# A change to a kernel

A Trainium2 kernel in raw Bass. Each change is traced through the code before it is run; then its result is given, and at the end why.

## The inputs

From the reference program:

~~~python
kernel_name = 'mk_adaln_ffn_d2_seqx_r8_590d56'
~~~

The reference program's inputs, by name, type and shape:

~~~text
x: float32 [16, 128, 256]
cond_2048: float32 [16, 256]
L0_cond_Wq: float32 [128, 128]
L0_cond_Wo: float32 [128, 128]
L0_ffn_lut: float32 [16]
L0_ffn_gate_idx: int32 [688, 256]
L0_ffn_up_idx: int32 [688, 256]
L0_ffn_down_idx: int32 [256, 688]
L1_cond_W_emb: float32 [256, 512]
L1_cond_b_emb: float32 [512]
L1_cond_g_norm: float32 [256]
L1_cond_W_qkv: float32 [256, 768]
L1_cond_g_q: float32 [16]
L1_cond_g_k: float32 [16]
L1_cond_W_out: float32 [256, 256]
L1_ffn_Wr: float32 [256, 4]
L1_ffn_br: float32 [4]
L1_ffn_Wg: float32 [4, 256, 1024]
L1_ffn_Wu: float32 [4, 256, 1024]
L1_ffn_Wd: float32 [4, 1024, 256]
~~~

## The kernel

This version passes the check below. Parts that the changes do not touch are left out, as marked.

~~~python
from contextlib import ExitStack
import numpy as np
import concourse.bass as bass
from concourse import mybir
F32 = mybir.dt.float32
BF16 = mybir.dt.bfloat16
I32 = mybir.dt.int32
ALU = mybir.AluOpType
ACT = mybir.ActivationFunctionType
AX = mybir.AxisListType
P = 128
B, D, T = 16, 128, 256
KT = T // P
H0, DK0 = 8, 16
PAIRS = H0 // 2
# ... lines 16 to 19 left out
LUT = 16
H1, DK1 = 16, 16
EPS = 1e-6
E, FF = 4, 1024
# ... lines 24 to 29 left out
REST = ROW - T
# ... lines 31 to 33 left out
LG = 8
LPC = 512 // (2 * LG)
LCOLS = LPC * LG
LUSED = 2 * GCOLS + MT * T
# ... lines 38 to 44 stand in the diff
NEWTON = 3
C_V = C_ROWS + SLOTS
C_G = C_V + 1
C_R = C_G + LG
C_T = C_R + P
C_BV = C_T + 1
C_N = C_BV + B
def constants():
    c = np.zeros((P, C_N), np.float32)
# ... lines 54 to 62 stand in the diff
    c[:, C_G:C_G + LG] = p[:, None] // LUT == np.arange(LG)
    c[:, C_R:C_R + P] = np.arange(P)
    c[:, C_T] = p
# ... lines 66 to 72 stand in the diff
        def sem(name):
            return ctx.enter_context(nc.semaphore(name))
        PA, PB, PC, PD = (ctx.enter_context(nc.psum_tensor(n, [P, 1024], F32)) for n in ("PA", "PB", "PC", "PD"))
        cst = sb("cst", [P, C_N])
        ident = cst[:, C_ID:C_ID + P]
        identb = sb("identb", [P, P], BF16)
        ones = sb("ones", [P, P])
        ck = sb("ck", [P, KT, B])
# ... lines 81 to 84 left out
        def f32(*shape):
            n = int(np.prod(shape))
            v = arena[:, at[0]:at[0] + n]
            at[0] += n
            return v
# ... lines 90 to 95 left out
        all_hi, all_lo = w_parts[:, 0:3 * HALF], w_parts[:, 3 * HALF:6 * HALF]
        (wg_hi, wu_hi, wd_hi), (wg_lo, wu_lo, wd_lo) = ([v[:, k * HALF:(k + 1) * HALF] for k in range(3)]
                                                        for v in (all_hi, all_lo))
# ... lines 99 to 105 stand in the diff
        at_w0 = at[0]
        w0t = bf(2, WCOLS).rearrange("p (h c) -> p h c", h=2)
        w0_hi, w0_lo = w0t[:, 0, :], w0t[:, 1, :]
        idx = arena[:, at_w0:at_w0 + WCOLS].bitcast(I32)
        idxb = arena[:, at_c:at_c + WCOLS // 2].bitcast(BF16)
        at_lookup = at[0]
        hot = bf(2, LHOT).rearrange("p (a c) -> p a c", a=2)
# ... lines 113 to 117 left out
        def w0(w, which, kt, m):
# ... lines 119 to 127 left out
        def part(shape, dt=F32):
            n = int(np.prod(shape[1:])) * (1 if dt == F32 else 2) // (1 if dt == F32 else 4)
            v = small[:, small_at[0]:small_at[0] + n]
            small_at[0] += n
            assert small_at[0] <= SMALL
            if dt != F32:
                v = v.bitcast(dt)
            names = "abcd"[:len(shape) - 1]
            if len(names) == 1:
                return v
            return v.rearrange(f"p ({' '.join(names)}) -> p {' '.join(names)}", **dict(zip(names, shape[1:])))
        wq1 = sb("wq1", [P, P])
        wq3 = sb("wq3", [P, PAIRS, 2, 4, 16])
# ... lines 141 to 152 stand in the diff
        mcol = part([P, KT, PAIRS, P], BF16)
        probs = sb("probs", [P, 4, 1024])
        vu = sb("vu", [P, 2, KT, H0, HS])
        cq = part([P, 2 * T])
        cn = part([P, T])
# ... lines 158 to 164 stand in the diff
        small_at[0] = 0
        wemb = sb("wemb", [P, KT, 2 * T])
        bemb = sb("bemb", [P, 4])
        gnorm = sb("gnorm", [P, KT])
        gcol = sb("gcol", [P, KT, B])
        scol = sb("scol", [P, KT, B])
        wqkv = sb("wqkv", [P, KT, 3 * T])
        gqk = sb("gqk", [P, 2, DK1])
        gg = sb("gg", [P, DK1])
        gb = sb("gb", [P, 1])
        w2 = sb("w2", [P, KT, T + E])
        w2T = sb("w2T", [P, KT, T])
        wr = sb("wr", [P, KT, E])
        br = sb("br", [P, E])
# ... lines 179 to 188 left out
        qk = part([P, 2, H1, DK1])
# ... lines 190 to 203 left out
        ex = sb("ex", [P, B, E])
# ... lines 205 to 209 left out
        first = sb("first", [P, E])
        place = sb("place", [P, B, E])
        slotf = sb("slotf", [P, B])
        slot = sb("slot", [P, B], I32)
        tef = sb("tef", [P, SLOTS])
        te = sb("te", [P, SLOTS], I32)
        pad = wst[0:1, 2, 0:REST]
# ... lines 217 to 226 left out
        hT_hi, hT_lo = (probs[:, 2, n * 512:(n + 1) * 512].bitcast(BF16) for n in range(2))
        xT_hi, xT_lo = (probs[:, 3, n * T:(n + 1) * T].bitcast(BF16).rearrange("p (n t) -> p n t", n=2) for n in range(2))
        yo = probs[:, 3, 512:1024].rearrange("p (n t) -> p n t", n=2)
        S = {}
# ... lines 231 to 239 stand in the diff
            "ssq", "rstd", "nwx", "xr", "xt3", "xnT", "qkv", "sq", "raw", "mean", "ms", "nw", "qkn", "qg", "h4", "l4",
            "qT", "qTe", "kTe", "s3", "e3", "v1", "c3", "cq1", "rd3", "on", "oT", "t3", "te3", "lg",
            "wst00", "wst10", "wst20", "wst01", "wst11", "wst21", "wsh0", "wsh1", "wsl0", "wsl1", "wsl2",
            "rv", "r", "rx", "rp", "te", "slot", "rows", "asel", "bsel", "inv", "tokn",
            "xld0", "xld1", "res0", "res1", "tT", "th", "tl", "gu", "gs", "uu", "hm", "hT", "hTh", "hTl", "y", "yo", "so0", "so1")
# ... lines 245 to 288 stand in the diff
            def keep_tokens(b):
                sp.wait_ge(S["te3"], b + 1)
                sp.dma_start(tok_x[bass.ds(b * P, P), :], rows[:, bass.ds(b, 1), 0:T].rearrange("p b t -> p (b t)")
                             ).then_inc(S["kept"], 16)
            def weight_pieces(u, par):
                for n in range(3):
                    if not (isinstance(u, int) and u < 2):
                        sp.wait_ge(S[f"wsl{n}"], u - 1)
                    sp.dma_start(wst[:, n, par * SUB:(par + 1) * SUB], w_all[:, bass.ds(u * PIECE + n * SUB, SUB)]
                                 ).then_inc(S[f"wst{n}{par}"], 16)
# ... lines 299 to 309 left out
            sp.wait_ge(S["rows"], 1)
            sp.dma_start(tok_r[0:TOK, T:REST].rearrange("(b p) t -> p b t", p=P), rows[:, :, 2 * T:ROW], allow_slow_non_contiguous=True).then_inc(S["wkept"], 16)
        @block.gpsimd
        def _(pool):
            nc.gpsimd.memset(ones[:], 1.0).then_inc(S["ones"], 1)
            nc.gpsimd.memset(wz[:], 0.0).then_inc(S["ones"], 1)
            nc.gpsimd.memset(pad, 0.0).then_inc(S["ones"], 1)
            def context_parts(b):
                pool.wait_ge(S["c"], b + 1)
                o = bass.ds(b * P, P)
                c32 = c_out.rearrange("p (k t) -> p k t", k=KT)
                nc.gpsimd.tensor_tensor(c_hi[:, :, o], c32, wz[:].unsqueeze(2).broadcast_to([P, KT, P]), ALU.add
# ... lines 322 to 375 stand in the diff
            pool.dma_start(tok_x[TOK:TOK + 1, :], pad[:, 0:T]).then_inc(S["pad"], 16)
            pool.dma_start(tok_r[TOK:TOK + 1, :], pad).then_inc(S["pad"], 16)
            pool.wait_ge(S["x1"], B)
            def weight_high(u, par):
# ... lines 380 to 382 left out
                pool.dma_start(all_hi[:, o], w_all[:, o]).then_inc(S[f"wsh{par}"], 16)
# ... lines 384 to 388 left out
            def gather_in(j):
                if j >= 2:
                    pool.wait_ge(S["tT"], j - 1)
                pool.indirect_dma_start(xin[:, j % 2, :], None, tok_x,
                                        bass.IndirectOffsetOnAxis(ap=tokn[:, j:j + 1], axis=0)).then_inc(S[f"xld{j % 2}"], 16)
            def gather_rest(j):
                if j >= 2:
                    pool.wait_ge(S["yo"], j - 1)
                pool.indirect_dma_start(xres[:, j % 2, :], None, tok_r,
                                        bass.IndirectOffsetOnAxis(ap=tokn[:, j:j + 1], axis=0)).then_inc(S[f"res{j % 2}"], 16)
# ... lines 399 to 403 left out
            pool.wait_ge(S["pad"], 32)
            pool.wait_ge(S["kept"], 16 * B)
# ... lines 406 to 408 left out
            pool.wait_ge(S["keep"], 16)
            pool.wait_ge(S["wkept"], 16)
# ... lines 411 to 420 left out
                pool.wait_ge(S[f"so{j}"], 16 * ((SLOTS - j + 1) // 2))
        @block.scalar
# ... lines 423 to 445 stand in the diff
                    act.wait_ge(S["ctx"], b - 1)
                nc.scalar.copy(vu[:, par, :, :, 0:DK0], PD[:, 0:T].rearrange("p (k h d) -> p k h d", k=KT, h=H0)
                               ).then_inc(S["vu"], 1)
            def exps(b, c):
                unless_first(act, S["ctx"], b)
                for s in range(2):
                    act.wait_ge(S["st"], 8 * b + 2 * c + s + 1)
                    o = slice(s * 512, (s + 1) * 512)
                    nc.scalar.activation(probs[:, c, o], PC[:, o], ACT.Exp, scale=SCALE0).then_inc(S["ex"], 1)
            def context_out(b):
                act.wait_ge(S["wo"], b + 1)
                unless_first(act, S["cl"], b)
# ... lines 458 to 484 stand in the diff
                body(2 * u + 1, 1)
                body(2 * u + 2, 0)
            body(LAST, 1, after=False)
# ... lines 488 to 496 stand in the diff
            context_out(LAST)
            def sum_squares(b):
# ... lines 499 to 501 left out
                nc.scalar.activation(sqx[:].unsqueeze(1), rows[:, bass.ds(b, 1), T:2 * T], ACT.Square,
                                     scale=T ** -0.5, accum_out=ssq[:, bass.ds(b, 1)]).then_inc(S["ssq"], 1)
            def gate_chunk(c, before=True):
                for m in range(MT):
# ... lines 506 to 518 left out
                    nc.scalar.copy(h_hi[0:n, m, :], hf[0:n, m % 2, :]).then_inc(S["hh"], 1)
# ... lines 520 to 529 left out
            def modulated(b):
# ... lines 531 to 533 left out
                for kt in range(KT):
                    nc.scalar.activation(xnT[:, kt, :], PB[:, 512 + kt * P:512 + (kt + 1) * P], ACT.Identity,
                                         scale=gcol[:, kt, bass.ds(b, 1)], bias=scol[:, kt, bass.ds(b, 1)]).then_inc(S["xnT"], 1)
# ... lines 537 to 605 left out
            nc.scalar.activation(ex[:], ex[:], ACT.Exp).then_inc(S["rx"], 1)
            def x_high(j, par):
                act.wait_ge(S["tT"], j + 1)
                nc.scalar.copy(xT_hi[:, par, :], PD[:, 0:T]).then_inc(S["th"], 1)
            def gate(j):
                act.wait_ge(S["gu"], j + 1)
                unless_first(act, S["hm"], j)
                nc.scalar.activation(gs, PA[:], ACT.Silu).then_inc(S["gs"], 1)
            def h_high(j):
                act.wait_ge(S["hT"], j + 1)
                unless_first(act, S["y"], j)
                nc.scalar.copy(hT_hi, PC[:]).then_inc(S["hTh"], 1)
# ... lines 618 to 634 left out
        def _(pe):
            mm = nc.tensor.matmul
# ... lines 637 to 653 stand in the diff
                pe.wait_ge(S[f"xs{par}"], 16 * (half + 1))
                unless_first(pe, S["cq"], b)
                for kt in range(KT):
# ... lines 657 to 664 stand in the diff
                    ins = mm(PB[:, s * 512 + qt * T:s * 512 + (qt + 1) * T],
                             qs[r, par, c * T + qt * P:c * T + (qt + 1) * P], ks[r, par, c * T:(c + 1) * T],
                             start=True, stop=True)
                ins.then_inc(S["sa"], 1)
            def scores_T(b, par, c, s):
                pp, kt = c // KT, c % KT
                pe.wait_ge(S["q2"], b + 1)
                unless_first(pe, S["ex"], 8 * b + 2 * c + s - 1)
                r = slice(64 * s, 64 * s + 64)
                for n in range(2):
                    pr = 2 * pp + n
                    ins = mm(PC[:, s * 512 + n * T:s * 512 + (n + 1) * T],
# ... lines 677 to 702 stand in the diff
                for pr in range(PAIRS):
                    for qt in range(KT):
                        ins = pe.transpose(M[:, pr * T + qt * P:pr * T + (qt + 1) * P], mcol[:, qt, pr, :], identb[:])
# ... lines 706 to 714 stand in the diff
            for pr in range(PAIRS):
                project(0, 0, pr)
            for c in range(4):
# ... lines 718 to 739 stand in the diff
                body(2 * u + 1, 1, u)
                body(2 * u + 2, 0, u)
            body(LAST, 1, U - 1, after=False)
            for c in range(4):
                for s in range(2):
                    scores_T(LAST, 1, c, s)
# ... lines 746 to 756 stand in the diff
                pe.wait_ge(S["ex"], 8 * B)
                for m in range(4):
                    for kt in range(KT):
                        ins = mm(PC[:, m * B:(m + 1) * B], wemb[:, kt, m * P:(m + 1) * P], ck[:, kt, :],
# ... lines 761 to 768 left out
            pe.wait_ge(S["w0"], LCH)
            def chunk(c):
# ... lines 771 to 783 left out
                def down(m):
                    n = P if m < MT - 1 else MLAST
                    pe.wait_ge(S["hl"], MT * c + m + 1)
                    if m == 0 and isinstance(c, int):
                        pe.wait_ge(S["c"], B)
                        pe.wait_ge(S["gcol"], 4)
                        pe.wait_ge(S["w2"], 1)
# ... lines 791 to 828 left out
            def turn(b):
                for n, (src, done) in enumerate(((q4, "qTe"), (k4, "kTe"))):
                    pe.wait_ge(S["l4"], 2 * b + n + 1)
                    unless_first(pe, S[done], b)
                    bank = PC[:, n * 512:(n + 1) * 512].bitcast(BF16)
# ... lines 834 to 837 left out
            def scores1(b, c):
# ... lines 839 to 841 left out
                for s in range(2):
                    r = slice(64 * s, 64 * s + 64)
                    for n in range(4):
                        pr = 4 * c + n
# ... lines 846 to 962 left out
            down(SLOTS - 1, expert_of(SLOTS - 1))
        @block.vector
# ... lines 965 to 975 stand in the diff
            dve.wait_ge(S["cst"], 16)
# ... lines 977 to 1001 stand in the diff
                        dve.wait_ge(S["sa"], 8 * b + 2 * c + s + 1)
                        if c == s == 0:
                            unless_first(dve, S["mc"], 3 * b)
                        v.tensor_reduce(nmax[:, c, s, :], PB[:, s * 512:(s + 1) * 512].rearrange("p (a k) -> p a k", k=T),
                                        AX.X, ALU.max, negate=True).then_inc(S["max"], 1)
                        if before and 2 * c + s < 3:
                            normalise(b - 2, 2 * c + s + 1)
                dve.wait_ge(S["max"], 8 * b + 8)
                unless_first(dve, S["mt"], b)
                cols = mcol.rearrange("p q r (s m) -> p r s q m", s=2)
                v.tensor_copy(cols[:, :, :, :, 48], nmax[:]).then_inc(S["mc"], 1)
                dve.wait_ge(S["mc"], 3 * b + 1)
                v.tensor_tensor(cols[:, :, :, :, 49], nmax[:], cols[:, :, :, :, 48], ALU.subtract).then_inc(S["mc"], 1)
                v.tensor_copy(mcol[:, :, :, 50::64].rearrange("p q r s -> p q (r s)"),
                              nbig[:, :, bass.ds(b, 1)].broadcast_to([P, KT, 2 * PAIRS])).then_inc(S["mc"], 1)
            def add_max(b, par):
                dve.wait_ge(S["mt"], b + 1)
                v.tensor_tensor(qs[:, par, :], PD[:, 512:1024].bitcast(BF16), qs[:, par, :], ALU.add).then_inc(S["q2"], 1)
            def normalise(b, step):
                if step == 0:
                    dve.wait_ge(S["ctx"], b + 1)
                    v.transpose(cq, PD[:, 0:2 * T]).then_inc(S["cq"], 1)
                elif step == 1:
                    dve.wait_ge(S["cq"], b + 1)
                    v.reciprocal(rden[:], cq.rearrange("p (n d) -> p n d", d=HS)[:, :, DK0]).then_inc(S["rd"], 1)
                elif step == 2:
                    dve.wait_ge(S["rd"], b + 1)
                    v.tensor_tensor(cn.rearrange("p (n s d) -> p s n d", s=2, d=DK0),
                                    cq.rearrange("p (s n d) -> p s n d", s=2, d=HS)[:, :, :, 0:DK0],
                                    rden[:].rearrange("p (s n) -> p s n", s=2).unsqueeze(3).broadcast_to([P, 2, T // HS, DK0]),
                                    ALU.mult).then_inc(S["cn"], 1)
                else:
                    dve.wait_ge(S["cn"], b + 1)
                    unless_first(dve, S["wo"], b)
                    v.transpose(cT, cn).then_inc(S["ct"], 1)
            def body(i, par, half, before=True, after=True):
# ... lines 1038 to 1051 stand in the diff
            body(2, 0, 1)
            with dve.Fori(1, U - 1) as u:
                body(2 * u + 1, 1, u)
                body(2 * u + 2, 0, u + 1)
# ... lines 1056 to 1062 left out
            dve.wait_ge(S["small3"], 16 * 9)
# ... lines 1064 to 1068 left out
            v.tensor_tensor(gg[:], gqk[:, 0], gqk[:, 1], ALU.mult).then_inc(S["gg"], 1)
# ... lines 1070 to 1072 left out
            v.tensor_scalar(gb[:], gb[:], -(DK1 ** 0.5), None, ALU.mult).then_inc(S["gb"], 1)
            dve.wait_ge(S["emb"], 1)
            for kt in range(KT):
                v.tensor_scalar(gcol[:, kt, :], PC[:, kt * B:(kt + 1) * B], bemb[:, kt:kt + 1], 1.0, ALU.add, ALU.add
                                ).then_inc(S["gcol"], 1)
                v.tensor_scalar(scol[:, kt, :], PC[:, (KT + kt) * B:(KT + kt + 1) * B], bemb[:, KT + kt:KT + kt + 1], None,
                                ALU.add).then_inc(S["gcol"], 1)
            dve.wait_ge(S["gcol"], 4)
            for kt in range(KT):
                v.tensor_scalar(gcol[:, kt, :], gcol[:, kt, :], gnorm[:, kt:kt + 1], None, ALU.mult).then_inc(S["gcol"], 1)
            dve.wait_ge(S["w2r"], 1)
            v.tensor_copy(w2[:, :, T:T + E], PC[:, 512:512 + KT * E].rearrange("p (k e) -> p k e", k=KT)).then_inc(S["w2"], 1)
# ... lines 1085 to 1354 left out
def kernel(x, cond_2048, L0_cond_Wq, L0_cond_Wo, L0_ffn_lut, L0_ffn_gate_idx, L0_ffn_up_idx, L0_ffn_down_idx,
# ... lines 1356 to 1366 left out
    arrays = {
        "x": x, "cond": cond_2048, "condT": np.asarray(cond_2048).T.reshape(KT, P, B).transpose(1, 0, 2),
        "consts": constants(), "wqT": np.asarray(L0_cond_Wq).T, "woT": np.asarray(L0_cond_Wo).T,
        "lut": np.tile(np.asarray(L0_ffn_lut), LG).reshape(P, 1),
# ... lines 1371 to 1382 left out
    args = [nc.dram_tensor(k, a.shape, mybir.dt.from_np(a.dtype), kind="ExternalInput").ap() for k, a in arrays.items()]
    out = nc.dram_tensor("out", (TOK, T), F32, kind="ExternalOutput").ap()
# ... lines 1385 to 1390 stand in the diff
~~~

## The check

Each version is built for the chip and then run in the instruction-level simulator with its race detector on. The run must end, and the outputs must be finite and agree with the reference within bounds. A version can fail by a data race, a semaphore race, a deadlock, NaN or inf, wrong values, a read of memory that it has not written, or a refusal by the build. The simulator fills memory that was never written with NaN and refuses most reads of bytes that still belong to an earlier tile.

## Change 1, to the kernel above

~~~diff
--- before.py
+++ after.py
@@ -38,7 +38,7 @@
 LCH = -(-LUSED // LCOLS)
 WCOLS = LCH * LCOLS
 LHOT = LPC * P
-C_ID, C_TRI, C_SQ, C_SK, C_EV, C_ROWS = 0, P, 2 * P, 2 * P + 1, 2 * P + 2, 2 * P + 3
+C_ID, C_TRI, C_EV, C_ROWS = 0, P, 2 * P, 2 * P + 1
 HS = 32
 GROUP = P // HS
 RSQRT = 0x5f3759df
@@ -54,9 +54,7 @@
     p = np.arange(P)
     c[:, C_ID:C_ID + P] = np.eye(P)
     c[:, C_TRI:C_TRI + P] = p[:, None] < p[None, :]
-    slot, r = p % 64 // 16, p % 64
-    c[:, C_SQ] = np.where((slot == 2) | (r == 50), -1, 0)
-    c[:, C_SK] = np.where(slot == 1, -1, np.where((r == 48) | (r == 49), 1, 0))
+    r = p % 64
     c[:, C_EV] = (r == 48) | (r == 49)
     c[:, C_ROWS:C_ROWS + SLOTS] = np.arange(SLOTS)
     c[:, C_V] = p % LUT
@@ -66,7 +64,7 @@
     c[:, C_BV:C_BV + B] = P * (np.arange(B) - B)
     return c
 def program(nc, x, cond, condT, consts, wqT, woT, lut, idx_all, w_emb, b_emb, g_norm, w_qkv, g_q, g_k,
-            w_out, w_outT, w_r, b_r, w_all, out, tok_x, tok_r, idx_low):
+            w_out, w_outT, w_r, b_r, w_all, out, tok_x, tok_r, idx_low, absent_d):
     with ExitStack() as ctx:
         def sb(name, shape, dt=F32):
             return ctx.enter_context(nc.sbuf_tensor(name, shape, dt))
@@ -99,7 +97,7 @@
         PIECE = 3 * HALF // B
         SUB = PIECE // 3
         xall = f32(B, T).rearrange("p (b t) -> p b t", b=B)
-        mk = f32(B, T).rearrange("p (b t) -> p b t", b=B)
+        mk = f32(2, T).rearrange("p (b t) -> p b t", b=2)
         at_c = at[0]
         c_hi = bf(KT, TOK).rearrange("p (k t) -> p k t", k=KT)
         c_lo = bf(KT, TOK).rearrange("p (k t) -> p k t", k=KT)
@@ -141,12 +139,10 @@
         wo1 = sb("wo1", [P, P])
         lutc = sb("lutc", [P, 2])
         lutw = sb("lutw", [P, 2, LG], BF16)
-        absent_row = sb("absent_row", [1, P], BF16)
         nbig = sb("nbig", [P, KT, B])
         xs = part([P, 2, T])
         xm = part([P, 2, T])
-        absent = part([P, 2, T], BF16)
-        A = part([P, PAIRS * T], BF16)
+        low = part([P, PAIRS * T], BF16)
         qs = part([P, 2, PAIRS * T], BF16)
         ks = part([P, 2, PAIRS * T], BF16)
         nmax = sb("nmax", [P, PAIRS, 2, KT])
@@ -158,7 +154,8 @@
         wst = sb("wst", [P, 3, FF])
         rden = sb("rden", [P, 2 * T // HS])
         cT = wst[:, 2, ROW:ROW + T]
-        q32 = wst[:, 0, :]
+        present = wst[0:B, 0, 0:T]
+        absent = wst[0:B, 0, T:T + T // 2].bitcast(BF16)
         c_out = wst[:, 1, FF - T:FF]
         sil = wst[:, 0, :].rearrange("p (n t) -> p n t", n=2)
         hf = wst[:, 1, :].rearrange("p (n t) -> p n t", n=2)
@@ -231,9 +228,9 @@
         def new(*names):
             for n in names:
                 S[n] = sem("s_" + n)
-        new("x", "mk", "x_rest", "mk_rest", "cst", "ck", "wq", "lut", "small3", "wqkv", "idx", "idxc", "idxs", "hot0", "hot1", "pad", "keep", "kept", "wkept", "ones", "init", "wq3", "kprep",
+        new("x", "x_mid", "x_rest", "mk0", "mk1", "cond", "absent", "absd", "wo1", "cst", "ck", "wq", "lut", "small3", "wqkv", "idx", "idxc", "idxs", "hot0", "hot1", "pad", "keep", "kept", "wkept", "ones", "init", "wq3", "kprep",
             "lutl", "lutw", "onehot", "lmm", "w0",
-            "xm", "xs0", "xs1", "absent", "pq", "a", "q32", "qk", "kh", "kk", "sa", "max", "mc", "mt", "q2", "st", "ex", "v", "vu", "ctx", "cq", "rd", "cn", "ct",
+            "xm", "xs0", "xs1", "pq", "qa", "ka", "lo", "pt0", "pt1", "sa", "max", "mc", "mt", "q2", "st", "ex", "v", "vu", "ctx", "cq", "rd", "cn", "ct",
             "wo", "c", "ch", "cl",
             "g", "sil", "u", "hf", "hh", "hl", "dn", "x1",
             "w2a", "w2r", "w2", "emb", "gcol", "gg", "gb", "gmx",
@@ -245,44 +242,59 @@
         def unless_first(engine, semaphore, count):
             if not (isinstance(count, int) and count <= 0):
                 engine.wait_ge(semaphore, count)
+        def hot_rows(c):
+            return idx_low[:, bass.ds(c * LHOT, LHOT)].unsqueeze(1).broadcast_to([LG, LUT, LHOT])
         block = ctx.enter_context(nc.Block())
         LAST = B - 1
         U = B // 2
         @block.sync
         def _(sp):
-            first, rest = slice(0, 2), slice(2, B)
-            masks = cond.rearrange("(o b) t -> o b t", o=1).broadcast_to([P, B, T])
-            sp.dma_start(xall[:, first], x[first].rearrange("b d t -> d b t")).then_inc(S["x"], 16)
-            sp.dma_start(mk[:, first], masks[:, first]).then_inc(S["mk"], 16)
+            def load_x(b, par):
+                sp.dma_start(xs[:, par, :], x[bass.ds(b, 1)].rearrange("b d t -> d (b t)")).then_inc(S[f"xs{par}"], 16)
+            def load_mask(b, par):
+                if not (isinstance(b, int) and b < 2):
+                    sp.wait_ge(S["xm"], b - 1)
+                sp.dma_start(mk[:, par, :], cond[bass.ds(b, 1), :].broadcast_to([P, T])).then_inc(S[f"mk{par}"], 16)
+            def heads(t):
+                return t.rearrange("(s r) c -> s r c", s=2)
+            def patch(b, par, h):
+                o = slice(h * 512, (h + 1) * 512)
+                sp.wait_ge(S["ka"], 2 * b + h + 1)
+                sp.dma_start(heads(ks[:, par, o])[:, 50, :].rearrange("s (r t) -> s r t", t=T),
+                             absent_d[bass.ds(b, 1), :].unsqueeze(1).broadcast_to([2, 2, T])).then_inc(S[f"pt{h}"], 16)
+                sp.wait_ge(S["lo"], 2 * b + h + 1)
+                for t, r in ((qs, 32), (ks, 16)):
+                    sp.dma_start(heads(t[:, par, o])[:, r:r + 16, :], heads(low[:, o])[:, r:r + 16, :]).then_inc(S[f"pt{h}"], 16)
+            def patches(b, par):
+                patch(b, par, 0)
+                patch(b, par, 1)
+            def load_next(i, par, mask=True):
+                sp.wait_ge(S["v"], i)
+                load_x(i + 1, 1 - par)
+                if mask:
+                    load_mask(i + 3, 1 - par)
+                patches(i + 1, 1 - par)
+            sp.dma_start(xall[:, 0:2], x[0:2].rearrange("b d t -> d b t")).then_inc(S["x"], 16)
+            load_mask(0, 0)
             sp.dma_start(wq1[:], wqT).then_inc(S["wq"], 16)
             sp.dma_start(cst[:], consts).then_inc(S["cst"], 16)
-            sp.dma_start(idx, idx_all.rearrange("g (v c) -> (g v) c", v=LUT)).then_inc(S["idx"], 16)
-            sp.dma_start(wo1[:], woT).then_inc(S["wq"], 16)
-            sp.dma_start(xall[:, rest], x[rest].rearrange("b d t -> d b t")).then_inc(S["x_rest"], 16)
-            sp.dma_start(mk[:, rest], masks[:, rest]).then_inc(S["mk_rest"], 16)
-            def load_x(b, par):
-                sp.dma_start(xs[:, par, :], x[bass.ds(b, 1)].rearrange("b d t -> d (b t)")).then_inc(S[f"xs{par}"], 16)
-            def load_hot(i, par):
-                if not (isinstance(i, int) and i < 2):
-                    sp.wait_ge(S["lmm"], i - 1)
-                sp.dma_start(hot[:, par, :], idx_low[:, bass.ds(i * LHOT, LHOT)].unsqueeze(1).broadcast_to([LG, LUT, LHOT])
-                             ).then_inc(S[f"hot{par}"], 16)
-            def load_next(i, par):
-                sp.wait_ge(S["v"], i)
-                load_x(i + 1, 1 - par)
-                load_hot(i + 1, 1 - par)
+            load_mask(1, 1)
+            sp.dma_start(present, cond).then_inc(S["cond"], 16)
             load_x(0, 0)
             load_x(1, 1)
-            sp.wait_ge(S["idxc"], 1)
-            sp.dma_start(idx_low.rearrange("g (v c) -> (g v) c", v=LUT), idxb).then_inc(S["idxs"], 16)
-            sp.wait_ge(S["idxs"], 16)
-            load_hot(0, 0)
-            load_hot(1, 1)
-            with sp.Fori(1, U) as u:
+            sp.dma_start(xall[:, 2:4], x[2:4].rearrange("b d t -> d b t")).then_inc(S["x_mid"], 16)
+            sp.wait_ge(S["absent"], 1)
+            sp.dma_start(absent_d, absent).then_inc(S["absd"], 16)
+            load_mask(2, 0)
+            load_mask(3, 1)
+            sp.wait_ge(S["absd"], 16)
+            patches(0, 0)
+            patches(1, 1)
+            with sp.Fori(1, U - 1) as u:
                 load_next(2 * u - 1, 1)
                 load_next(2 * u, 0)
-            for i in range(B, LCH):
-                load_hot(i, i % 2)
+            load_next(LAST - 2, 1, mask=False)
+            load_next(LAST - 1, 0, mask=False)
             sp.wait_ge(S["x1"], B)
             sp.wait_ge(S["pad"], 32)
             sp.dma_start(tok_r[0:TOK, 0:T].rearrange("(b p) t -> p b t", p=P), rows[:, :, T:2 * T]).then_inc(S["keep"], 16)
@@ -322,54 +334,46 @@
                                         ).then_inc(S["ch"], 1)
                 pool.wait_ge(S["ch"], b + 1)
                 nc.gpsimd.tensor_tensor(c_lo[:, :, o], c32, c_hi[:, :, o], ALU.subtract).then_inc(S["cl"], 1)
-            def projected(b, par):
-                nc.gpsimd.tensor_tensor(xm[:, par, :].unsqueeze(1), xall[:, bass.ds(b, 1), :], mk[:, bass.ds(b, 1), :],
+            def projected(b, par, half):
+                pool.wait_ge(S[f"mk{par}"], 16 * half + 16)
+                nc.gpsimd.tensor_tensor(xm[:, par, :].unsqueeze(1), xall[:, bass.ds(b, 1), :], mk[:, par, :].unsqueeze(1),
                                         ALU.mult).then_inc(S["xm"], 1)
-                nc.gpsimd.tensor_tensor(absent[0:1, par, :].unsqueeze(1), ones[0:1, 0:1].unsqueeze(1).broadcast_to([1, 1, T]),
-                                        mk[0:1, bass.ds(b, 1), :], ALU.subtract).then_inc(S["xm"], 1)
-            def keys(b, par, n):
-                if n == 0 and not (isinstance(b, int) and b < 2):
-                    pool.wait_ge(S["st"], 8 * (b - 1))
-                o = slice(n * 512, (n + 1) * 512)
-                pool.wait_ge(S["a"], 2 * b + n + 1)
-                nc.gpsimd.tensor_tensor(ks[:, par, o], A[:, o], cst[:, C_SK:C_SK + 1].broadcast_to([P, 512]), ALU.mult
-                                        ).then_inc(S["kh"], 1)
-                pool.wait_ge(S["q32"], 2 * b + n + 1)
-                pool.wait_ge(S["kh"], 2 * b + n + 1)
-                nc.gpsimd.tensor_tensor(ks[:, par, o], ks[:, par, o], q32[:, o], ALU.add).then_inc(S["kk"], 1)
-            def body(i, par, before=True, after=2):
-                if after >= 2:
+            def body(i, par, half, before=True, after=True):
+                if after:
                     pool.wait_ge(S["pq"], 2 * i + 2)
-                    projected(i + 2, par)
-                if after >= 1:
-                    keys(i + 1, 1 - par, 0)
+                    projected(i + 2, par, half)
                 if before:
                     context_parts(i - 2)
-                if after >= 1:
-                    keys(i + 1, 1 - par, 1)
-            pool.wait_ge(S["ones"], 3)
             pool.wait_ge(S["x"], 16)
-            pool.wait_ge(S["mk"], 16)
-            projected(0, 0)
+            projected(0, 0, 0)
+            projected(1, 1, 0)
             nc.gpsimd.memset(vu[:], 1.0).then_inc(S["ones"], 1)
-            projected(1, 1)
-            pool.wait_ge(S["cst"], 16)
-            keys(0, 0, 0)
-            keys(0, 0, 1)
+            pool.wait_ge(S["idx"], 16)
+            nc.gpsimd.tensor_copy(idxb, idx).then_inc(S["idxc"], 1)
+            pool.wait_ge(S["idxc"], 1)
+            pool.dma_start(idx_low.rearrange("g (v c) -> (g v) c", v=LUT), idxb).then_inc(S["idxs"], 16)
+            pool.wait_ge(S["idxs"], 16)
+            for c in range(2):
+                pool.dma_start(hot[:, c, :], hot_rows(c)).then_inc(S[f"hot{c}"], 16)
+            pool.wait_ge(S["x_mid"], 16)
+            pool.wait_ge(S["pq"], 2)
+            projected(2, 0, 1)
+            body(1, 1, 1, before=False)
+            for dst, src in ((wemb[:], w_emb.rearrange("(k p) n -> p k n", p=P)), (bemb[:], b_emb), (gnorm[:], g_norm),
+                             (gqk[:, 0, :], g_q.broadcast_to([P, DK1])), (gqk[:, 1, :], g_k.broadcast_to([P, DK1])),
+                             (w2[:, :, 0:T], w_out.rearrange("(k p) n -> p k n", p=P)),
+                             (w2T[:], w_outT.rearrange("(k p) n -> p k n", p=P)),
+                             (wr[:], w_r.rearrange("(k p) n -> p k n", p=P)), (br[:], b_r.broadcast_to([P, E]))):
+                pool.dma_start(dst, src).then_inc(S["small3"], 16)
+            pool.dma_start(wqkv[:], w_qkv.rearrange("(k p) n -> p k n", p=P)).then_inc(S["wqkv"], 16)
             pool.wait_ge(S["x_rest"], 16)
-            pool.wait_ge(S["mk_rest"], 16)
-            projected(2, 0)
-            keys(1, 1, 0)
-            keys(1, 1, 1)
-            body(1, 1, before=False)
-            pool.wait_ge(S["idxs"], 16)
-            body(2, 0)
+            body(2, 0, 2)
             with pool.Fori(1, U - 2) as u:
-                body(2 * u + 1, 1)
-                body(2 * u + 2, 0)
-            body(LAST - 2, 1)
-            body(LAST - 1, 0, after=1)
-            body(LAST, 1, after=0)
+                body(2 * u + 1, 1, u + 1)
+                body(2 * u + 2, 0, u + 2)
+            body(LAST - 2, 1, U - 1)
+            body(LAST - 1, 0, 0, after=False)
+            body(LAST, 1, 0, after=False)
             context_parts(LAST - 1)
             context_parts(LAST)
             pool.wait_ge(S["ones"], 4)
@@ -423,23 +427,19 @@
         def _(act):
             act.dma_start(ck[:], condT).then_inc(S["ck"], 16)
             act.dma_start(lutc[:, 0:1], lut).then_inc(S["lut"], 16)
-            for dst, src in ((wemb[:], w_emb.rearrange("(k p) n -> p k n", p=P)), (bemb[:], b_emb), (gnorm[:], g_norm),
-                             (gqk[:, 0, :], g_q.broadcast_to([P, DK1])), (gqk[:, 1, :], g_k.broadcast_to([P, DK1])),
-                             (w2[:, :, 0:T], w_out.rearrange("(k p) n -> p k n", p=P)),
-                             (w2T[:], w_outT.rearrange("(k p) n -> p k n", p=P)),
-                             (wr[:], w_r.rearrange("(k p) n -> p k n", p=P)), (br[:], b_r.broadcast_to([P, E]))):
-                act.dma_start(dst, src).then_inc(S["small3"], 16)
-            act.dma_start(wqkv[:], w_qkv.rearrange("(k p) n -> p k n", p=P)).then_inc(S["wqkv"], 16)
+            act.dma_start(idx, idx_all.rearrange("g (v c) -> (g v) c", v=LUT)).then_inc(S["idx"], 16)
+            act.dma_start(wo1[:], woT).then_inc(S["wo1"], 16)
+            act.dma_start(xall[:, 4:B], x[4:B].rearrange("b d t -> d b t")).then_inc(S["x_rest"], 16)
             def fixed():
                 act.wait_ge(S["cst"], 16)
             fixed()
-            def round_q(b, n):
-                o = slice(n * 512, (n + 1) * 512)
-                act.wait_ge(S["pq"], 2 * b + n + 1)
-                unless_first(act, S["qk"], 2 * b)
-                unless_first(act, S["kk"], 2 * b)
-                nc.scalar.activation(A[:, o], PA[:, 0:512], ACT.Identity, bias=cst[:, C_EV:C_EV + 1]).then_inc(S["a"], 1)
-                nc.scalar.copy(q32[:, o], PA[:, 0:512]).then_inc(S["q32"], 1)
+            def stacks(b, par, h):
+                o = slice(h * 512, (h + 1) * 512)
+                act.wait_ge(S["pq"], 2 * b + h + 1)
+                if not (isinstance(b, int) and b < 2):
+                    act.wait_ge(S["st"], 8 * (b - 1))
+                nc.scalar.activation(ks[:, par, o], PA[:, o], ACT.Identity, bias=cst[:, C_EV:C_EV + 1]).then_inc(S["ka"], 1)
+                nc.scalar.copy(qs[:, par, o], PA[:, o]).then_inc(S["qa"], 1)
             def values(b, par):
                 act.wait_ge(S["v"], b + 1)
                 if not (isinstance(b, int) and b < 2):
@@ -458,27 +458,27 @@
                 nc.scalar.copy(c_out, PD[:, 512:512 + T]).then_inc(S["c"], 1)
             def looked_up(c):
                 act.wait_ge(S["lmm"], c + 1)
-                nc.scalar.copy(w0t[:, :, bass.ds(c * LCOLS, LCOLS)], PA[:, 512:1024].rearrange("p (h c) -> p h c", h=2)
+                nc.scalar.copy(w0t[:, :, bass.ds(c * LCOLS, LCOLS)], PD[:, 512:1024].rearrange("p (h c) -> p h c", h=2)
                                ).then_inc(S["w0"], 1)
-            act.wait_ge(S["idx"], 16)
-            nc.scalar.copy(idxb, idx).then_inc(S["idxc"], 1)
+            def load_hot(c, par):
+                act.dma_start(hot[:, par, :], hot_rows(c)).then_inc(S[f"hot{par}"], 16)
+            for b in range(2):
+                for h in range(2):
+                    stacks(b, b, h)
             act.wait_ge(S["ones"], 4)
-            for b in range(2):
-                for n in range(2):
-                    round_q(b, n)
             def body(i, par, before=True, after=True):
                 exps(i - 1, 0)
                 values(i - 1, 1 - par)
                 exps(i - 1, 1)
-                if after:
-                    round_q(i + 1, 0)
+                looked_up(i - 1)
+                load_hot(i + 1, 1 - par)
                 exps(i - 1, 2)
                 if before:
                     context_out(i - 2)
                 exps(i - 1, 3)
                 if after:
-                    round_q(i + 1, 1)
-                looked_up(i - 1)
+                    stacks(i + 1, 1 - par, 0)
+                    stacks(i + 1, 1 - par, 1)
             body(1, 1, before=False)
             body(2, 0)
             with act.Fori(1, U - 1) as u:
@@ -488,9 +488,9 @@
             exps(LAST, 0)
             values(LAST, 1)
             exps(LAST, 1)
+            looked_up(LAST)
+            exps(LAST, 2)
             context_out(LAST - 1)
-            looked_up(B - 1)
-            exps(LAST, 2)
             exps(LAST, 3)
             for c in range(B, LCH):
                 looked_up(c)
@@ -637,17 +637,13 @@
             pe.wait_ge(S["wq3"], 4)
             pe.wait_ge(S["cst"], 16)
             pe.wait_ge(S["init"], 2)
-            pe.wait_ge(S["absent"], 2)
-            pe.wait_ge(S["ones"], 4)
-            pe.wait_ge(S["wq"], 32)
+            pe.wait_ge(S["wq"], 16)
             def project(b, par, pr):
                 if pr == 0:
-                    pe.wait_ge(S["xm"], 2 * b + 2)
+                    pe.wait_ge(S["xm"], b + 1)
                 if pr % 2 == 0:
-                    unless_first(pe, S["q32"], 2 * b + pr // 2)
-                o = slice(pr % 2 * T, (pr % 2 + 1) * T)
-                mm(PA[:, o], wq3[:, pr].rearrange("p a b c -> p (a b c)"), xm[:, par, :], start=True, stop=False)
-                ins = mm(PA[:, o], absent_row[:], absent[0:1, par, :], start=False, stop=True)
+                    unless_first(pe, S["lo"], 2 * b + pr // 2 - 1)
+                ins = mm(PA[:, pr * T:(pr + 1) * T], wq3[:, pr].rearrange("p a b c -> p (a b c)"), xm[:, par, :], start=True, stop=True)
                 if pr % 2:
                     ins.then_inc(S["pq"], 1)
             def project_v(b, par, half):
@@ -657,8 +653,7 @@
                     ins = mm(PD[:, kt * P:(kt + 1) * P], xs[:, par, kt * P:(kt + 1) * P], wq1[:], start=True, stop=True)
                 ins.then_inc(S["v"], 1)
             def scores(b, par, c, s):
-                pe.wait_ge(S["qk"], 2 * b + 1 + c // 2)
-                pe.wait_ge(S["kk"], 2 * b + 1 + c // 2)
+                pe.wait_ge(S[f"pt{c // 2}"], 48 * b + 48)
                 unless_first(pe, S["max"], 8 * b + 2 * c + s - 1)
                 r = slice(64 * s, 64 * s + 64)
                 for qt in range(KT):
@@ -677,26 +672,29 @@
                              ks[r, par, pr * T + kt * P:pr * T + (kt + 1) * P], qs[r, par, pr * T:(pr + 1) * T],
                              start=True, stop=True)
                 ins.then_inc(S["st"], 1)
-            def contexts(b, par):
+            def contexts(b, par, s):
                 pe.wait_ge(S["vu"], b + 1)
                 pe.wait_ge(S["ex"], 8 * b + 8)
-                for s in range(2):
-                    for kt in range(KT):
-                        for pr in range(PAIRS):
-                            o = s * 512 + (pr % 2) * T
-                            ins = mm(PD[pr * HS:(pr + 1) * HS, s * T:(s + 1) * T], vu[:, par, kt, 2 * pr + s, :],
-                                     probs[:, (pr // 2) * KT + kt, o:o + T], start=(kt == 0), stop=(kt == KT - 1))
-                ins.then_inc(S["ctx"], 1)
+                for kt in range(KT):
+                    for pr in range(PAIRS):
+                        o = s * 512 + (pr % 2) * T
+                        ins = mm(PD[pr * HS:(pr + 1) * HS, s * T:(s + 1) * T], vu[:, par, kt, 2 * pr + s, :],
+                                 probs[:, (pr // 2) * KT + kt, o:o + T], start=(kt == 0), stop=(kt == KT - 1))
+                if s == 1:
+                    ins.then_inc(S["ctx"], 1)
             def look_up(c, par):
                 pe.wait_ge(S["onehot"], c + 1)
-                unless_first(pe, S["w0"], c)
-                bank = PA[:, 512:1024].rearrange("p (h c) -> p h c", h=2)
+                pe.wait_ge(S["q2"], min(c + 1, B) if isinstance(c, int) else c + 1)
+                if isinstance(c, int) and c >= B:
+                    pe.wait_ge(S["c"], LAST)
+                bank = PD[:, 512:1024].rearrange("p (h c) -> p h c", h=2)
                 for j in range(LPC):
                     ins = mm(bank[:, :, j * LG:(j + 1) * LG], hot[:, par, j * P:(j + 1) * P],
                              lutw[:].rearrange("p h g -> p (h g)"), start=True, stop=True)
                 ins.then_inc(S["lmm"], 1)
             def max_rows(b):
                 pe.wait_ge(S["mc"], 3 * b + 3)
+                unless_first(pe, S["w0"], b)
                 if not (isinstance(b, int) and b < 2):
                     pe.wait_ge(S["c"], b - 1)
                 M = PD[:, 512:1024].bitcast(BF16)
@@ -706,9 +704,7 @@
                 ins.then_inc(S["mt"], 1)
             def outputs0(b):
                 pe.wait_ge(S["ct"], b + 1)
-                pe.wait_ge(S["q2"], min(b + 2, B) if isinstance(b, int) else b + 2)
-                if isinstance(b, int) and b == LAST:
-                    pe.wait_ge(S["c"], LAST)
+                pe.wait_ge(S["w0"], LCH if isinstance(b, int) and b == LAST else b + 2)
                 for qt in range(KT):
                     ins = mm(PD[:, 512 + qt * P:512 + (qt + 1) * P], cT[:, qt * P:(qt + 1) * P], wo1[:], start=True, stop=True)
                 ins.then_inc(S["wo"], 1)
@@ -718,22 +714,27 @@
                 for s in range(2):
                     scores(0, 0, c, s)
                 project(1, 1, c)
+            pe.wait_ge(S["init"], 2)
             max_rows(0)
+            pe.wait_ge(S["ones"], 4)
             def body(i, par, half, before=True, after=True):
                 for c in range(4):
                     for s in range(2):
                         scores(i, par, c, s)
                         scores_T(i - 1, 1 - par, c, s)
-                    if after:
-                        project(i + 1, 1 - par, c)
                     if c == 0:
                         project_v(i - 1, 1 - par, half)
                     if c == 1:
                         look_up(i - 1, 1 - par)
                     if c == 2 and before:
                         outputs0(i - 2)
+                    if c >= 2 and after:
+                        project(i + 1, 1 - par, 2 * c - 4)
+                        project(i + 1, 1 - par, 2 * c - 3)
+                contexts(i - 1, 1 - par, 0)
                 max_rows(i)
-                contexts(i - 1, 1 - par)
+                contexts(i - 1, 1 - par, 1)
+            pe.wait_ge(S["wo1"], 16)
             body(1, 1, 0, before=False)
             body(2, 0, 0)
             with pe.Fori(1, U - 1) as u:
@@ -746,11 +747,12 @@
                 if c == 0:
                     project_v(LAST, 1, U - 1)
                 if c == 1:
+                    look_up(LAST, 1)
                     outputs0(LAST - 1)
-                    look_up(B - 1, (B - 1) % 2)
             for c in range(B, LCH):
                 look_up(c, c % 2)
-            contexts(LAST, 1)
+            contexts(LAST, 1, 0)
+            contexts(LAST, 1, 1)
             def norm_and_router():
                 pe.wait_ge(S["small3"], 16 * 9)
                 pe.wait_ge(S["ck"], 16)
@@ -965,11 +967,8 @@
         def _(dve):
             v = nc.vector
             v.memset(wq3[:], 0.0).then_inc(S["wq3"], 1)
-            v.memset(absent_row[:], 0.0).then_inc(S["absent"], 1)
             v.memset(mcol, 0.0).then_inc(S["init"], 1)
-            dve.wait_ge(S["absent"], 1)
-            v.memset(absent_row[:, 50::64], 1.0).then_inc(S["absent"], 1)
-            dve.wait_ge(S["wq"], 32)
+            dve.wait_ge(S["wq"], 16)
             dve.wait_ge(S["wq3"], 1)
             for s in range(3):
                 v.tensor_copy(wq3[:, :, :, s, :], wq1[:].rearrange("p (r a d) -> p r a d", r=PAIRS, a=2)).then_inc(S["wq3"], 1)
@@ -977,25 +976,25 @@
             v.tensor_copy(identb[:], ident).then_inc(S["init"], 1)
             dve.wait_ge(S["ck"], 16)
             v.tensor_scalar(nbig[:], ck[:], -NEG, None, ALU.mult).then_inc(S["kprep"], 1)
-            dve.wait_ge(S["lut"], 16)
-            v.tensor_copy(lutw[:, 0, 0:1], lutc[:, 0:1]).then_inc(S["lutl"], 1)
-            dve.wait_ge(S["lutl"], 1)
-            v.tensor_tensor(lutc[:, 1:2], lutc[:, 0:1], lutw[:, 0, 0:1], ALU.subtract).then_inc(S["lutl"], 1)
-            dve.wait_ge(S["lutl"], 2)
-            for h in range(2):
-                v.tensor_scalar(lutw[:, h, :], cst[:, C_G:C_G + LG], lutc[:, h:h + 1], None, ALU.mult).then_inc(S["lutw"], 1)
-            dve.wait_ge(S["kprep"], 1)
+            dve.wait_ge(S["cond"], 16)
+            v.tensor_scalar(absent, present, -1.0, 1.0, ALU.mult, ALU.add).then_inc(S["absent"], 1)
+            def table():
+                dve.wait_ge(S["lut"], 16)
+                v.tensor_copy(lutw[:, 0, 0:1], lutc[:, 0:1]).then_inc(S["lutl"], 1)
+                dve.wait_ge(S["lutl"], 1)
+                v.tensor_tensor(lutc[:, 1:2], lutc[:, 0:1], lutw[:, 0, 0:1], ALU.subtract).then_inc(S["lutl"], 1)
+                dve.wait_ge(S["lutl"], 2)
+                for h in range(2):
+                    v.tensor_scalar(lutw[:, h, :], cst[:, C_G:C_G + LG], lutc[:, h:h + 1], None, ALU.mult
+                                    ).then_inc(S["lutw"], 1)
             def one_hot(c, par, half):
                 dve.wait_ge(S[f"hot{par}"], 16 * half + 16)
                 v.tensor_scalar(hot[:, par, :], hot[:, par, :], cst[:, C_V:C_V + 1], None, ALU.is_equal).then_inc(S["onehot"], 1)
-            def stack(b, par):
-                if not (isinstance(b, int) and b < 2):
-                    dve.wait_ge(S["st"], 8 * (b - 1))
-                for n in range(2):
-                    dve.wait_ge(S["q32"], 2 * b + n + 1)
-                    o = slice(n * 512, (n + 1) * 512)
-                    v.scalar_tensor_tensor(out=qs[:, par, o], in0=A[:, o], scalar=cst[:, C_SQ:C_SQ + 1], in1=q32[:, o],
-                                           op0=ALU.mult, op1=ALU.add).then_inc(S["qk"], 1)
+            def lows(b, par, h):
+                dve.wait_ge(S["qa"], 2 * b + h + 1)
+                unless_first(dve, S[f"pt{h}"], 48 * b)
+                o = slice(h * 512, (h + 1) * 512)
+                v.tensor_tensor(low[:, o], PA[:, o], qs[:, par, o], ALU.subtract).then_inc(S["lo"], 1)
             def maxima(b, before=False):
                 for c in range(4):
                     for s in range(2):
@@ -1038,14 +1037,20 @@
                 if before:
                     normalise(i - 2, 0)
                 maxima(i, before)
+                if after:
+                    lows(i + 1, 1 - par, 0)
                 one_hot(i, par, half)
-                if after:
-                    stack(i + 1, 1 - par)
                 add_max(i, par)
-            stack(0, 0)
+                if after:
+                    lows(i + 1, 1 - par, 1)
+            dve.wait_ge(S["kprep"], 1)
+            lows(0, 0, 0)
+            lows(0, 0, 1)
             maxima(0)
-            stack(1, 1)
+            table()
+            lows(1, 1, 0)
             add_max(0, 0)
+            lows(1, 1, 1)
             dve.wait_ge(S["lutw"], 2)
             one_hot(0, 0, 0)
             body(1, 1, 0, before=False)
@@ -1385,6 +1390,7 @@
     tok_x = nc.dram_tensor("tok_x", (TOK + 1, T), F32, kind="Internal").ap()
     tok_r = nc.dram_tensor("tok_r", (TOK + 1, REST), F32, kind="Internal").ap()
     idx_low = nc.dram_tensor("idx_low", (LG, WCOLS // LG * P), BF16, kind="Internal").ap()
-    program(nc, *args, out, tok_x, tok_r, idx_low)
+    absent_d = nc.dram_tensor("absent_d", (B, T), BF16, kind="Internal").ap()
+    program(nc, *args, out, tok_x, tok_r, idx_low, absent_d)
     got = run_bass_kernel_spmd(nc, [arrays], core_ids=[0]).results[0]["out"]
     return got.reshape(B, D, T)
~~~

### Trace

1. Hunks, in order.
- Constants: C_SQ and C_SK go, C_EV moves. New DRAM tensor `absent_d`.
- Arena: `mk` shrinks from B to 2 slots. `absent_row` goes, `A` becomes `low`, `q32` becomes `present`/`absent` in wst[0:B,0,:].
- Semaphores renamed: `pt0`, `pt1`, `ka`, `qa`, `lo`, `mk0`, `mk1`, and others.
- SP: masks per batch, patch DMAs into qs/ks.
- Pool: `projected`, the index cast, the idx_low store, first hot loads, small weights.
- ACT: `stacks`, later hot loads. `looked_up` reads PD[512:1024].
- PE: four projections over both PA banks, `look_up` in PD bank 1, `contexts` split by s.
- DVE: `lows`, `table`, `absent`.

2. Stack values. wq3 is zero in slot 3, so PA rows 48 to 63 are 0. The old qs row 50 was absent minus absent, 0; the new copy gives 0. ks rows 48 and 49 get bias 1, as before. ks row 50 comes from `absent_d`. qs rows 32:48 and ks rows 16:32 take `low` = PA minus bf16(PA), the terms that C_SQ and C_SK produced. Row 114 and the upper half follow by `heads` with s=2. The arithmetic agrees.

3. PA banks. pr 0,1 fill bank 0 and pr 2,3 fill bank 1. Can PE overwrite one still being read? `project(b)` waits lo 2b-1 for pr 0 and 2b for pr 2. `lows` waits `qa`, which follows the `ka` activation on ACT. For b=2 the waits are 3 and 4, exactly lows(1,0) and lows(1,1). ACT and DVE take one bank in turn, so no collision.

4. Reuse of qs, ks and low. `stacks(b)` waits st 8(b-1), the end of scores_T(b-2). `lows(b,h)` waits pt{h} 48b, so earlier patches have finished reading `low`. Scores wait 48b+48 for three DMAs of 16. Can a DMA of b+1 fill that count early? patch(1,1,0) waits ka 3, which needs pq 3, and PE issues those projections after scores(0,0,0,*) waited pt0 48. patch(1,1,1) follows scores(0,0,2,*), which waited pt1 48. In a middle trip project(i+1) begins after scores with c=2, past both pt waits. The count is sound.

5. PD bank 1 in trip i=5. look_up(4) waits q2 5, so add_max(4) has read the maxima. outputs0(3) waits w0 5. max_rows(5) waits w0 5 and c 4, covering looked_up(4) and context_out(3). At the tail, look_up(15) waits q2 16, outputs0(14) waits w0 16, look_up(16) waits c 15, and outputs0(15) waits w0 LCH.

6. The removed `unless_first(pe, S["w0"], c)`: would look_up(17) overtake looked_up(16)? ACT's `load_hot(i + 1, ...)` runs for i=1..15, so the last chunk loaded is 16. LUSED's terms are on left-out lines. LCH=17 fits this exact loading; more chunks would be unserved. The printed lines do not settle it, and no fault is shown.

7. Hot slots. In body i ACT waits lmm i before loading c=i+1 into the slot of i-1, read and released. DVE at c=2 waits hot0 32: Pool's load of 0 and ACT's of 2, ordered through lmm. idx_low is complete at idxs 16 before any hot load.

8. Masks. load_mask(2,0) waits xm 1 and load_mask(4,0) waits xm 3, each after the slot's reader. Pool body(1,1,1) uses batch 3 with mk1 32, body(12) uses batch 14 with half 7, and body(13) uses 15 with half 7: 8 loads each, 128. SP's last masked trip, i=12, loads mask 15. xall 2:4 is covered by x_mid and 4: by x_rest.

9. Does the new order cycle? For i=5, PE finishes scores_T(4) and project(6), ACT runs stacks(6), DVE passes lows(6,0), then one_hot(5), then add_max(5). That needs max_rows(5), needing mc 18, w0 5 and c 4, all produced from maxima(5) or earlier. lows(6,1) then frees patch(6,1), needed only at scores(6) c=2. At i=1, look_up(0) needs one_hot(0), which needs add_max(0) and lows(1,1,1); PE issued max_rows(0) and project(1) before body(1). No cycle appears.

10. Removed Pool waits on `ones` 3: is wz ready for context_parts(0)? Pool waits c 1, raised by ACT after its wait on ones 4, so the memsets are ordered. vu is covered by the same ACT wait. wo1 has its own wait before outputs0. `present` is waited by cond, and `absent` reaches DRAM before patches through absd 16. C_G and C_V reads follow DVE's cst wait.

11. contexts(i-1,0) starts after vu i and ex 8i. max_rows between the halves writes the other bank, so the zero regions of PD bank 0 stay intact. `ctx` rises after s=1.

12. Operands. `lows` has one PSUM input and an SBUF bf16 output, which DVE may do. Pool touches only SBUF. The patch DMAs are the odd ones: `heads(t[:, par, o])[:, r:r+16, :]` steps 64 partitions in dim 0 and one partition in dim 1. The Trainium skill's page "DMA: Bandwidth & Descriptors" warns that such a non-leading partition step builds and runs but mis-addresses on the chip, the partition coming from dim 0 only. It describes silicon and says the build accepts the pattern. It does not say how the simulator addresses it. Modelled as on chip, a step of one row would leave the tensor and give an access out of bounds or wrong data. Addressed flat, the data goes where the code means. This stays open.

13. Weighing: every counted semaphore and bank closes, and the arithmetic is unchanged. The riskiest new access is the patch DMA into qs and ks. Its ordering closes by `pe.wait_ge(S[f"pt{c // 2}"], 48 * b + 48)`, while its two partition dims remain the main doubt, followed by the unseen LCH. The forecast is a pass, with an out-of-range or misplaced access as the alternative.

Verdict before the run: it passes the check (chance of passing: 66 in 100).

### Result

The version was refused by the build.

~~~text
AssertionError: Cannot rearrange SBTensorHandle or PSumTensorHandle across different partitions
  line 291, in _: patches(0, 0)
  line 269, in patches: patch(b, par, 0)
  line 263, in patch: sp.dma_start(heads(ks[:, par, o])[:, 50, :].rearrange("s (r t) -> s r t", t=T),
  line 259, in heads: return t.rearrange("(s r) c -> s r c", s=2)
~~~

## Trying a fix

The message refuses a rearrange across partitions. It comes from `heads`, called by `patch(0, 0, 0)` from `patches(0, 0)`: `"(s r) c -> s r c"` with s=2 splits the 128 partitions of `ks` into two dimensions. Step 12 doubted this pattern but expected the build to accept it. The change's `heads` set the refusal off, and the `qs`, `ks` and `low` copies in `patch` use it too. A repair must keep partitions in dim 0, so each DMA takes one half, starting at 64 * s. Three DMAs become six, which raise `pt{h}` by 96 per batch. The two waits that count 48 must therefore count 96, or scores would start after part of a patch.

~~~diff
--- before.py
+++ after.py
@@ -256,14 +256,15 @@
                     sp.wait_ge(S["xm"], b - 1)
                 sp.dma_start(mk[:, par, :], cond[bass.ds(b, 1), :].broadcast_to([P, T])).then_inc(S[f"mk{par}"], 16)
-            def heads(t):
-                return t.rearrange("(s r) c -> s r c", s=2)
             def patch(b, par, h):
                 o = slice(h * 512, (h + 1) * 512)
                 sp.wait_ge(S["ka"], 2 * b + h + 1)
-                sp.dma_start(heads(ks[:, par, o])[:, 50, :].rearrange("s (r t) -> s r t", t=T),
-                             absent_d[bass.ds(b, 1), :].unsqueeze(1).broadcast_to([2, 2, T])).then_inc(S[f"pt{h}"], 16)
+                for s in range(2):
+                    sp.dma_start(ks[64 * s + 50:64 * s + 51, par, o].rearrange("p (r t) -> p r t", t=T),
+                                 absent_d[bass.ds(b, 1), :].unsqueeze(1).broadcast_to([1, 2, T])).then_inc(S[f"pt{h}"], 16)
                 sp.wait_ge(S["lo"], 2 * b + h + 1)
                 for t, r in ((qs, 32), (ks, 16)):
-                    sp.dma_start(heads(t[:, par, o])[:, r:r + 16, :], heads(low[:, o])[:, r:r + 16, :]).then_inc(S[f"pt{h}"], 16)
+                    for s in range(2):
+                        q = slice(64 * s + r, 64 * s + r + 16)
+                        sp.dma_start(t[q, par, o], low[q, o]).then_inc(S[f"pt{h}"], 16)
             def patches(b, par):
                 patch(b, par, 0)
@@ -654,5 +655,5 @@
                 ins.then_inc(S["v"], 1)
             def scores(b, par, c, s):
-                pe.wait_ge(S[f"pt{c // 2}"], 48 * b + 48)
+                pe.wait_ge(S[f"pt{c // 2}"], 96 * b + 96)
                 unless_first(pe, S["max"], 8 * b + 2 * c + s - 1)
                 r = slice(64 * s, 64 * s + 64)
@@ -993,5 +994,5 @@
             def lows(b, par, h):
                 dve.wait_ge(S["qa"], 2 * b + h + 1)
-                unless_first(dve, S[f"pt{h}"], 48 * b)
+                unless_first(dve, S[f"pt{h}"], 96 * b)
                 o = slice(h * 512, (h + 1) * 512)
                 v.tensor_tensor(low[:, o], PA[:, o], qs[:, par, o], ALU.subtract).then_inc(S["lo"], 1)
~~~

Every patch now slices partitions directly, and its only rearrange stays in the free dimension, so the refusal should go. Six DMAs of 16 match 96 in both waits, and patches of the next batch still follow the PE waits of this one. The final count per semaphore rises to 1536. The build stopped early, so a later fault in the large reordering may have been hidden; that is the main remaining risk, and a pass is likelier than not. Chance of passing: 72 in 100.

The patched version stopped with an error in the simulator.

~~~text
RuntimeError: Attempt to update semaphore #118 s_hot0 but it's being used by a software dma
~~~

### A second try, on top of the first

The first fault is gone: the build passed. A second fault, hidden by the refusal, now shows in the simulator. It refuses an update of `s_hot0` because a software DMA already uses it. The change lets Pool load chunks 0 and 1 with `pool.dma_start(hot[:, c, :], hot_rows(c))`, which raises `hot0` and `hot1` through software descriptors. ACT's `load_hot(i + 1, 1 - par)` then raises the same two through hardware descriptors: `body(1, ...)` loads chunk 2 on `hot0`, and `body(2, ...)` chunk 3 on `hot1`. One kind of issuer must own each semaphore that a software DMA uses. ACT already issues the later chunks, so it takes the first two after `idxs` reaches 16. The other printed DMA semaphores show no such mix.

~~~diff
--- before.py
+++ after.py
@@ -355,6 +355,4 @@
             pool.dma_start(idx_low.rearrange("g (v c) -> (g v) c", v=LUT), idxb).then_inc(S["idxs"], 16)
             pool.wait_ge(S["idxs"], 16)
-            for c in range(2):
-                pool.dma_start(hot[:, c, :], hot_rows(c)).then_inc(S[f"hot{c}"], 16)
             pool.wait_ge(S["x_mid"], 16)
             pool.wait_ge(S["pq"], 2)
@@ -467,4 +465,7 @@
                 for h in range(2):
                     stacks(b, b, h)
+            act.wait_ge(S["idxs"], 16)
+            load_hot(0, 0)
+            load_hot(1, 1)
             act.wait_ge(S["ones"], 4)
             def body(i, par, before=True, after=True):
~~~

Now `hot0` and `hot1` are raised by ACT alone, and the counts in `one_hot` stay the same. Pool reaches the `idx_low` store without needing later ACT work, since ACT issues the `idx` load first, so the new wait cannot close a cycle. All hot reads of `idx_low` follow it on ACT. Pool keeps its own wait before `c_hi` reuses the bytes. A further race hidden in the reordering remains possible. Chance of passing: 76 in 100.

The patched version passed the check.

The pass confirms that direct partition slices get through the build and that ACT may own `hot0` and `hot1`. It does not prove every hunk alone, and the patched version was not run on a chip. The patch cures both faults for the check. It gives up Pool's issue of chunks 0 and 1, which now wait behind ACT's four opening `stacks` calls, and it splits each `patch` into six transfers.

## Why change 1 failed

Two rules decide the case. A `rearrange` on an SBUF or PSUM handle may not go across partitions. The refusal states it, and it fires while the view is formed, before any row is picked, so no wait, count or value was tested. Before the change nothing printed needed such a view: `qs` and `ks` were built by compute instructions over whole partitions, with the terms chosen by the `C_SQ` and `C_SK` columns.

The second rule comes from the simulator: a semaphore already in use by a software DMA may not be raised by another kind of issuer. The Trainium skill's page "DMA: Bandwidth & Descriptors" says which is which: DMAs from GpSimd have software-made descriptors, those from SP and ACT hardware-made ones. Before the change SP's `load_hot` made all the hot loads, so one kind of issuer raised both semaphores. Moving the first two to Pool and the rest to ACT broke that.

On a chip. The build refuses this version, so no program exists and nothing reaches a chip.

The trace in hindsight. Step 12 reached the right operand and judged it wrongly. From the page "DMA: Bandwidth & Descriptors" it took that the build accepts such a pattern. That page does say an SBUF view like `(k p) f -> p k f` builds and runs, but for this `rearrange` the message decides otherwise. Having taken that, the step weighed only addressing. Step 2 rests on the same view where it lets row 114 and the upper half follow by `heads`. Step 13 kept the doubt but forecast a pass, and as the alternative it named only an out-of-range or misplaced access.

The print gave a warning: the passing kernel's visible on-chip rearranges all keep `p` as one undivided dim, while splits such as `"(k p) n -> p k n"` are made on DRAM tensors.

Step 7 missed the second fault. It named Pool's load of 0 and ACT's of 2 on `hot0`, and found them ordered through `lmm`, which holds. It did not ask whether the two issuers may share a semaphore. That fault stayed hidden until the build let the first patch through.

To carry over. When a change adds a `rearrange` to an SBUF or PSUM tensor, check that its partition dim stays whole; a DMA over rows of several blocks can be made as separate DMAs, each on one direct slice of partitions. When it moves a DMA to another engine, check that no semaphore used by a software DMA is also raised by another kind of issuer.
